# A change to a kernel

A Trainium2 kernel in raw Bass. Each change is traced through the code before it is run; then its result is given, and at the end why.

## The inputs

From the reference program:

~~~python
kernel_name = 'mk_cond_resid_d4_seqx_r4_8c9947'
~~~

The reference program's inputs, by name, type and shape:

~~~text
x: float32 [16, 256, 256]
cond_1024: float32 [16, 256]
L0_cond_position: float32 [256, 4, 2]
L0_cond_mod_w: float32 [256, 768]
L0_cond_mod_b: float32 [768]
L0_cond_w_qkv: float32 [256, 768]
L0_cond_w_out: float32 [256, 256]
L0_cond_q_norm_w: float32 [16]
L0_cond_k_norm_w: float32 [16]
L1_cond_W_f: float32 [256, 256]
L1_cond_b_f: float32 [256]
L1_cond_W_i: float32 [256, 256]
L1_cond_b_i: float32 [256]
L1_cond_W_h: float32 [256, 256]
L1_cond_b_h: float32 [256]
L2_cond_gate_w: float32 [768, 4]
L2_cond_gate_b: float32 [4]
L2_cond_time_w: float32 [256, 8]
L2_cond_time_b: float32 [8]
L2_cond_ew1: float32 [4, 256, 1024]
L2_cond_eb1: float32 [4, 1024]
L2_cond_ew2: float32 [4, 1024, 256]
L2_cond_eb2: float32 [4, 256]
L2_cond_sw1: float32 [256, 1024]
L2_cond_sb1: float32 [1024]
L2_cond_sw2: float32 [1024, 256]
L2_cond_sb2: float32 [256]
L3_cond_Wx: float32 [256, 256]
L3_cond_Wh: float32 [256, 256]
L3_cond_b: float32 [256]
~~~

## The kernel

This version passes the check below. Parts that the changes do not touch are left out, as marked.

~~~python
import concourse.bass as bass
from concourse import mybir
from contextlib import ExitStack
P = 128
B, T, D = 16, 256, 256
DC = D // P
TC = T // P
HEADS, HD = 16, 16
HP = HEADS // 2
SLOT = 64
NE, F = 4, 1024
FC = F // P
# ... lines 13 to 17 left out
SMALL_AT, SMALL_W = {}, 0
# ... lines 19 to 21 left out
def later(b):
    return not isinstance(b, int) or b > 0
PRIMED = 1
class Steps:
    def __init__(self, eng, sem, base=0):
        self.eng, self.sem, self.base, self.n, self.last = eng, sem, base, 0, None
    def op(self, ins, sem=None, value=None):
        if sem is None:
            self.n += 1
            sem, value = self.sem, self.base + self.n
        ins.then_inc(sem, 1)
        self.last = (sem, value)
    def fence(self):
        self.eng.wait_ge(*self.last)
    def link(self, ins, sem=None, value=None):
# ... lines 37 to 69 left out
def build(nc, x_tok, x_dm, small_in, mod_w, w_qkv, w_out, w_fih, ew1, ew2, sw1, sw2, wx, wh, out):
# ... lines 71 to 73 left out
    def sb(stack, name, shape, dt=fp32):
        return stack.enter_context(nc.sbuf_tensor(name, shape, dt))
    def ps(stack, name, shape):
        return stack.enter_context(nc.psum_tensor(name, shape, fp32))
    def sem(stack, name):
        return stack.enter_context(nc.semaphore(name))
    with hold:
        XT = sb(hold, "XT", [P, DC, B, T])
# ... lines 82 to 88 left out
        def vec(name, a=None, z=None):
            at = SMALL_AT[name]
            width = dict(SMALL)[name]
            return small[:, at + (a or 0):at + (width if z is None else z)]
# ... lines 93 to 97 left out
def attention(nc, env):
    fp32, fp32r, ALU, ACT, AX = (env[k] for k in ("fp32", "fp32r", "ALU", "ACT", "AX"))
    sb, ps, sem, vec = (env[k] for k in ("sb", "ps", "sem", "vec"))
    XT, small, ident, silu, eps8 = (env[k] for k in ("XT", "small", "ident", "silu", "eps8"))
    int32 = mybir.dt.int32
    st = ExitStack()
    with st:
# ... lines 105 to 127 left out
        QT = sb(st, "QT", [P, 2, HP, T], fp32r)
        KT = sb(st, "KT", [P, 2, HP, T], fp32r)
# ... lines 130 to 167 left out
        def await_full(eng, r, kind, j=0):
            eng.wait_ge(full[bank_of(kind, j)], fills_before(r, kind, j) + 1)
        def await_read(eng, r, kind, j=0):
# ... lines 171 to 173 left out
        def evacuate_qk(eng, copy, r, par, j):
            dst = (QT, KT)[j // 4]
# ... lines 176 to 179 left out
        block = st.enter_context(nc.Block())
        @block.sync
        def _(sp):
            x_view = env["x_tok"].rearrange("b (c p) d -> p b c d", p=P)
            sp.dma_start(small[:, :], env["small_in"]).then_inc(small_in_s, 16)
            sp.dma_start(xn[:, 0:4], x_view[:, 0:4]).then_inc(x_in[0], 16)
            sp.dma_start(modw[:], env["mod_w"].rearrange("(c p) n -> p c n", p=P)).then_inc(modw_in, 16)
            sp.dma_start(wqkv[:], env["w_qkv"].rearrange("(c p) n -> p c n", p=P)).then_inc(w_in, 16)
            for q in range(1, 4):
                sp.dma_start(xn[:, 4 * q:4 * q + 4], x_view[:, 4 * q:4 * q + 4]).then_inc(x_in[q], 16)
            sp.dma_start(wout[:], env["w_out"].rearrange("(c p) n -> p c n", p=P)).then_inc(xT_in, 16)
            for c in range(DC):
                sp.dma_start(XT[:, c], env["x_dm"][c * P:(c + 1) * P]).then_inc(xT_in, 16)
            later = env["later_loaded"]
            sp.dma_start(env["wfih_sb"][:], env["w_fih"].rearrange("(c p) n -> p c n", p=P)).then_inc(later, 16)
            sp.dma_start(env["wx_sb"][:], env["wx"].rearrange("(c p) n -> p c n", p=P)).then_inc(later, 16)
            sp.dma_start(env["wh_sb"][:], env["wh"].rearrange("(c p) n -> p c n", p=P)).then_inc(later, 16)
            def one(r, par):
                if has(r, 1):
                    await_read(sp, r, "max_rows")
                    for s in range(2):
                        row = SLOT * s + 3 * HD
                        sp.dma_start(QT[row:row + 1, 1 - par].bitcast(fp32), mT[s * HP:(s + 1) * HP, :].bitcast(fp32))\
                            .then_inc(max_moved, 16)
            rounds(sp, one)
            sp.wait_ge(max_moved, 32 * B)
        @block.gpsimd
        def _(pool):
# ... lines 208 to 242 left out
        def _(act):
            act.wait_ge(small_in_s, 16)
            nc.scalar.activation(sig[:].rearrange("p c b -> p (c b)"), vec("cond"), ACT.Sigmoid).then_inc(sig_ready, 1)
            def modulate(b):
# ... lines 247 to 252 left out
                for c in range(DC):
                    i = nc.scalar.activation(hT[:, c], pA[:, 0, c * T:(c + 1) * T], ACT.Identity,
                                             bias=modT[:, c, bass.ds(b, 1)], scale=modT[:, DC + c, bass.ds(b, 1)])
# ... lines 256 to 299 left out
        def _(dve):
# ... lines 301 to 346 left out
            w2 = vec("qk_w").rearrange("p (q e) -> p q e", q=2)
# ... lines 348 to 358 left out
            PREP, OUT = 13, 2
            norms_at = s.n
            NORMS = 2 * 4 * TC + 1 + 11 + 1
            def one(r, par):
                nonlocal s
                if isinstance(r, int):
                    done = norms_at + PREP * min(r + 2, B) + OUT * max(r - 1, 0) + (3 * NORMS if r > -1 else 0)
                else:
                    done = norms_at + PREP * (r + 2) + OUT * (r - 1) + 3 * NORMS
# ... lines 368 to 373 left out
                for kind, j, ahead in FILLS:
# ... lines 375 to 389 left out
                    elif kind == "norm_rows":
# ... lines 391 to 396 left out
                        nc.vector.tensor_tensor(o[:, j].rearrange("p (h e) -> p h e", e=HD), heads[:, :, 0:HD],
                                                rden[:, j].unsqueeze(2).broadcast_to([P, HEADS, HD]), ALU.mult).then_inc(free[k], 1)
                    elif kind == "project":
                        await_full(dve, r, kind, j)
                        dve.wait_ge(xT_in, 48)
                        for c in range(DC):
                            xv = XT[:, c, bass.ds(r - 1, 1)].rearrange("p o t -> p (o t)")
# ... lines 404 to 415 left out
            def root_of_squares(b, done):
# ... lines 417 to 425 left out
                nc.vector.tensor_tensor(y[:].rearrange("p t q h e -> p (t q h) e"), qk_psum,
                                        rs[:].unsqueeze(2).broadcast_to([P, TC * 2 * HEADS, HD]), ALU.mult).then_inc(y_ready, 1)
# ... lines 428 to 440 left out
        def _(pe):
# ... lines 442 to 473 left out
            def rows_of_qk(r, j):
                bank, done = filling(r, "qk_rows", j)
# ... lines 476 to 480 left out
                i.then_inc(done, 1)
            def one(r, par):
                def scores_max(h):
                    lo, g = SLOT * (h % 2), h // 2
                    bank, done = filling(r, "scores_max", h)
# ... lines 486 to 488 left out
                    i.then_inc(done, 1)
                def scores(h):
                    lo, g = SLOT * (h % 2), h // 2
                    bank, done = filling(r, "scores", h)
# ... lines 493 to 495 left out
                    i.then_inc(done, 1)
                def values(h):
                    await_read(pe, r, "scores", h)
                    lo, g = 2 * HD * (h % 4), h // 4
# ... lines 500 to 515 left out
                for kind, j, ahead in FILLS:
# ... lines 517 to 532 left out
                    elif kind == "max_rows":
                        bank, done = filling(r, kind)
# ... lines 535 to 537 left out
                        i.then_inc(done, 1)
# ... lines 539 to 543 left out
                    elif kind == "norm_rows":
                        bank, done = filling(r, kind, j)
# ... lines 546 to 549 left out
                        i.then_inc(done, 1)
                    elif kind == "out_rows":
                        bank, done = filling(r, kind)
# ... lines 553 to 558 left out
                        i.then_inc(done, 1)
                    else:
                        bank, done = filling(r, "project")
# ... lines 562 to 567 left out
                        i.then_inc(done, 1)
            rounds(pe, one)
def recurrence(nc, env):
    fp32, ALU, ACT = (env[k] for k in ("fp32", "ALU", "ACT"))
    sb, ps, sem, vec = (env[k] for k in ("sb", "ps", "sem", "vec"))
    XT, eps8, wfih = (env[k] for k in ("XT", "eps8", "wfih_sb"))
    N = 2 * T
    st = ExitStack()
    with st:
# ... lines 577 to 587 left out
        dve_step, pool_step, act_step = (sem(st, n) for n in ("dve_step2", "pool_step2", "act_step2"))
        zeros_ready = sem(st, "zeros_ready")
        products, gates, summed, inverse, normed, log_ready, cum, scales, hid_ready, added, mult_done, run_done = (
            [sem(st, f"{n}{u}") for u in range(2)] for n in
            ("products", "gates", "summed", "inverse", "normed", "log_ready", "cum", "scales", "hid_ready", "added",
             "mult_done", "run_done"))
        block = st.enter_context(nc.Block())
        PAIRS = B // 2
        @block.sync
        def _(sp):
            for pair in (gates, cum, normed, log_ready, hid_ready, scales, added):
                for signal in pair:
                    sp.sem_inc(signal, PRIMED)
        @block.tensor
        def _(pe):
            pe.wait_ge(env["later_loaded"], 48)
            def unit(p, u):
                pe.wait_ge(gates[u], PRIMED + 2 * p)
                pe.wait_ge(cum[u], PRIMED + 2 * p)
                for g in range(3):
                    for c in range(DC):
                        i = nc.tensor.matmul(pg[u][:, g], wfih[:, c, g * D + u * P:g * D + (u + 1) * P],
                                             XT[:, c, bass.ds(2 * p, 2)], start=(c == 0), stop=(c == DC - 1))
                i.then_inc(products[u], 1)
            with pe.Fori(0, PAIRS) as p:
                unit(p, 0)
                unit(p, 1)
# ... lines 615 to 629 left out
        def _(act):
            def first(p, u):
                act.wait_ge(products[u], p + 1)
                act.wait_ge(normed[u], PRIMED + 2 * p)
                act.wait_ge(log_ready[u], PRIMED + p)
                nc.scalar.activation(fg[:, u], pg[u][:, 0], ACT.Sigmoid, bias=vec("b_f", u, u + 1)).then_inc(gates[u], 1)
                nc.scalar.activation(ig[:, u], pg[u][:, 1], ACT.Sigmoid, bias=vec("b_i", u, u + 1)).then_inc(gates[u], 1)
            def second(p, u):
                act.wait_ge(normed[u], PRIMED + 2 * p + 1)
                nc.scalar.activation(fg[:, u], fg[:, u], ACT.Ln, bias=eps8[:, 0:1]).then_inc(log_ready[u], 1)
            def third(p, u):
                act.wait_ge(cum[u], PRIMED + 2 * p + 2)
                act.wait_ge(hid_ready[u], PRIMED + p)
                for j in range(2):
                    nc.scalar.activation(scaling[:, u, j * T:(j + 1) * T], logs[:, u, j, 0:T], ACT.Exp,
                                         bias=logs[:, u, j, T:T + 1], scale=-1.0).then_inc(act_step, 1)
                nc.scalar.activation(decay[:, u].rearrange("p (j t) -> p j t", j=2), logs[:, u, :, 1:T + 1], ACT.Exp).then_inc(scales[u], 1)
            flow(act, first, second, third)
        @block.gpsimd
        def _(pool):
            def first(p, u):
                pool.wait_ge(gates[u], PRIMED + 2 * p + 2)
                s = Steps(pool, pool_step, 2 * p + u)
                s.link(nc.gpsimd.tensor_tensor(total[:, u], fg[:, u], ig[:, u], ALU.add))
                nc.gpsimd.tensor_tensor(total[:, u], total[:, u], eps8[:, 0:1].broadcast_to([P, N]), ALU.add).then_inc(summed[u], 1)
            def second(p, u):
                pool.wait_ge(inverse[u], p + 1)
                nc.gpsimd.tensor_tensor(fg[:, u], fg[:, u], inv[:, u], ALU.mult).then_inc(normed[u], 1)
                nc.gpsimd.tensor_tensor(ig[:, u], ig[:, u], inv[:, u], ALU.mult).then_inc(normed[u], 1)
            def third(p, u):
                pool.wait_ge(hid_ready[u], PRIMED + p + 1)
                pool.wait_ge(products[1], p + 1)
                xv = XT[:, u, bass.ds(2 * p, 2)]
                nc.gpsimd.tensor_tensor(xv, xv, hid[:, u].rearrange("p (j t) -> p j t", j=2), ALU.add).then_inc(added[u], 1)
            flow(pool, first, second, third)
        @block.vector
        def _(dve):
# ... lines 667 to 669 left out
            def first(p, u):
                dve.wait_ge(summed[u], p + 1)
                dve.wait_ge(normed[u], PRIMED + 2 * p)
                nc.vector.reciprocal(inv[:, u], total[:, u]).then_inc(inverse[u], 1)
            def second(p, u):
                dve.wait_ge(log_ready[u], PRIMED + p + 1)
                dve.wait_ge(normed[u], PRIMED + 2 * p + 2)
                dve.wait_ge(scales[u], PRIMED + p)
                nc.vector.scalar_tensor_tensor(out=new[:, u], in0=pg[u][:, 2], scalar=vec("b_h", u, u + 1), in1=ig[:, u],
                                               op0=ALU.add, op1=ALU.mult).then_inc(dve_step, 1)
                for j in range(2):
                    nc.vector.tensor_tensor_scan(logs[:, u, j, 1:T + 1], fg[:, u, j * T:(j + 1) * T], zeros[:], 0.0,
                                                 ALU.add, ALU.add).then_inc(cum[u], 1)
            def third(p, u):
                dve.wait_ge(scales[u], PRIMED + p + 1)
                dve.wait_ge(added[u], PRIMED + p)
# ... lines 686 to 688 left out
                for j in range(2):
                    nc.vector.tensor_tensor_scan(hid[:, u, j * T:(j + 1) * T], new[:, u, j * T:(j + 1) * T], zeros[:], 0.0,
                                                 ALU.add, ALU.add).then_inc(run_done[u], 1)
# ... lines 692 to 699 left out
JOBS = {
# ... lines 701 to 706 left out
CH = 16
NCH = T // CH
def experts(nc, env):
    fp32, fp32r, ALU, ACT, AX = (env[k] for k in ("fp32", "fp32r", "ALU", "ACT", "AX"))
    sb, ps, sem, vec = (env[k] for k in ("sb", "ps", "sem", "vec"))
    XT, silu = env["XT"], env["silu"]
    st = ExitStack()
    with st:
        xhi = sb(st, "xhi", [P, DC, B, T], fp32r)
        xlo = sb(st, "xlo", [P, DC, B, T], fp32r)
        w1 = sb(st, "w1", [P, 2, 2, DC, F], fp32r)
        w2 = sb(st, "w2", [P, 2, 2, FC, D], fp32r)
        g = sb(st, "g", [P, 2, 2 * T])
        ghi = sb(st, "ghi", [P, 2, 2 * T], fp32r)
        glo = sb(st, "glo", [P, 2, 2 * T], fp32r)
        dve_step, pool_step = sem(st, "dve_step3"), sem(st, "pool_step3")
        w_split = sem(st, "w_split")
        up_done, gelu_done, hi_done, lo_done, down_done = ([sem(st, f"{n}{q}") for q in range(2)] for n in
                                                           ("up_done", "gelu_done", "hi_done", "lo_done", "down_done"))
        y_free = sem(st, "y_free")
# ... lines 727 to 731 left out
        def up(pe, ph, buf, f, xs, n):
            out = []
            for c in range(DC):
                w = [w1[:, buf, k, c, f * P:(f + 1) * P] for k in range(2)]
                out += products(pe, ph[f % 2][:, 0:n], w[0], w[1], xhi[:, c][xs], xlo[:, c][xs], c == 0, c == DC - 1)
            return out
        def down(pe, py, buf, f, n):
            out = []
            for m in range(DC):
                w = [w2[:, buf, k, f, m * P:(m + 1) * P] for k in range(2)]
                out += products(pe, py[:, m, 0:n], w[0], w[1], ghi[:, f % 2, 0:n], glo[:, f % 2, 0:n], f == 0, f == FC - 1)
            return out
        def split_hidden(dve, f, m, n):
            q = f % 2
            dve.wait_ge(gelu_done[q], m + 1)
            dve.wait_ge(down_done[q], m)
            nc.vector.tensor_copy(ghi[:, q, 0:n], g[:, q, 0:n]).then_inc(hi_done[q], 1)
            dve.wait_ge(hi_done[q], m + 1)
            nc.vector.tensor_tensor(glo[:, q, 0:n], g[:, q, 0:n], ghi[:, q, 0:n].bitcast(fp32), ALU.subtract).then_inc(lo_done[q], 1)
        def gelu(act, ph, bias, f, m, n):
            q = f % 2
            act.wait_ge(up_done[q], m + 1)
            act.wait_ge(lo_done[q], m)
            nc.scalar.activation(g[:, q, 0:n], ph[q][:, 0:n], ACT.Gelu_apprx_tanh, bias=bias).then_inc(gelu_done[q], 1)
        with ExitStack() as routed:
# ... lines 757 to 762 left out
            ones = sb(routed, "ones", [P, P])
            earlier = sb(routed, "earlier", [P, NE, NE])
# ... lines 765 to 771 left out
            ph = [ps(routed, f"ph{q}", [P, 512]) for q in range(2)]
            py = [ps(routed, f"py{q}", [P, DC, 512]) for q in range(2)]
            pgate = ps(routed, "pgate", [P, B * NE])
            ptime = ps(routed, "ptime", [P, 2 * NE * B])
            raw_in1, raw_in2, raw_used1, raw_used2, hi_copied = (sem(routed, n) for n in
                                                                 ("raw_in1", "raw_in2", "raw_used1", "raw_used2", "hi_copied"))
            gate_in, gate_mm, exp_in, exp_done, x_hi, x_split, tables = (
                sem(routed, n) for n in ("gate_in", "gate_mm", "exp_in", "exp_done", "x_hi", "x_split", "tables"))
            w_used = sem(routed, "w_used")
            block = routed.enter_context(nc.Block())
            ROUNDS = 4
            @block.sync
            def _(sp):
                for signal in up_done + gelu_done + hi_done + lo_done + down_done + [y_free]:
                    sp.sem_inc(signal, PRIMED)
                for e in range(NE + 1):
                    a, b = (env["ew1"][e], env["ew2"][e]) if e < NE else (env["sw1"], env["sw2"])
                    if e > 0:
                        sp.wait_ge(raw_used1, 2 * e)
                    sp.dma_start(raw1[:], a.rearrange("(c p) f -> p c f", p=P)).then_inc(raw_in1, 16)
                    if e > 0:
                        sp.wait_ge(raw_used2, 2 * e)
                    sp.dma_start(raw2[:], b.rearrange("(c p) d -> p c d", p=P)).then_inc(raw_in2, 16)
            @block.gpsimd
            def _(pool):
                nc.gpsimd.memset(ones[:], 1.0).then_inc(tables, 1)
                nc.gpsimd.memset(earlier[:], 0.0).then_inc(tables, 1)
                pool.wait_ge(tables, 2)
                for e in range(1, NE):
                    nc.gpsimd.memset(earlier[:, e, 0:e], 1.0).then_inc(tables, 1)
                def split_weights(e):
                    for w, raw, arrived, used in ((w1, raw1, raw_in1, raw_used1), (w2, raw2, raw_in2, raw_used2)):
                        pool.wait_ge(arrived, 16 * (e + 1))
                        if e >= 2:
                            pool.wait_ge(w_used, e - 1)
                        nc.gpsimd.tensor_copy(w[:, e % 2, 0], raw[:]).then_inc(used, 1)
                        pool.wait_ge(used, 2 * e + 1)
                        nc.gpsimd.tensor_tensor(w[:, e % 2, 1], raw[:], w[:, e % 2, 0].bitcast(fp32), ALU.subtract).then_inc(used, 1)
                    pool.wait_ge(raw_used1, 2 * e + 2)
                    pool.wait_ge(raw_used2, 2 * e + 2)
                    pool.sem_inc(w_split, 1)
                split_weights(0)
                for c in range(DC):
                    pool.wait_ge(x_hi, c + 1)
                    nc.gpsimd.tensor_tensor(xlo[:, c], XT[:, c], xhi[:, c].bitcast(fp32), ALU.subtract).then_inc(x_split, 1)
                for e in range(1, NE + 1):
                    split_weights(e)
            @block.scalar
            def _(act):
                act.wait_ge(exp_in, 1)
                nc.scalar.activation(lg[:], lg[:], ACT.Exp).then_inc(exp_done, 1)
                for e in range(NE):
                    with act.Fori(0, ROUNDS) as i:
                        for s in range(2):
                            _, nb, t0, t1, _, _ = JOBS[e][s]
                            for f in range(FC):
                                m = PRIMED + ((e * ROUNDS * 2 + s) * FC + f) // 2 + i * FC
                                gelu(act, ph, vec("eb1", e * FC + f, e * FC + f + 1), f, m, nb * (t1 - t0))
            @block.vector
            def _(dve):
                s = Steps(dve, dve_step)
                for c in range(DC):
                    nc.vector.tensor_copy(xhi[:, c], XT[:, c]).then_inc(x_hi, 1)
# ... lines 835 to 859 left out
                nc.vector.tensor_tensor(lg[:], lg[:], red[:].unsqueeze(2).broadcast_to([P, B, NE]), ALU.subtract).then_inc(exp_in, 1)
# ... lines 861 to 869 left out
                s.link(nc.vector.tensor_tensor(eq[:], eq[:], earlier[:].unsqueeze(1).broadcast_to([P, B, NE, NE]), ALU.mult))
                s.link(nc.vector.tensor_tensor(gt[:], gt[:], eq[:], ALU.add))
                s.link(nc.vector.reduce_sum(we[:], gt[:], AX.X))
                s.link(nc.vector.tensor_scalar(we[:], we[:], 1.5, None, ALU.is_lt))
                s.link(nc.vector.tensor_tensor(we[:], we[:], lg[:], ALU.mult))
                s.link(nc.vector.reduce_sum(red[:], we[:], AX.X))
                s.link(nc.vector.tensor_scalar(red[:], red[:], 1e-8, None, ALU.add))
                s.link(nc.vector.reciprocal(red[:], red[:]))
                s.link(nc.vector.tensor_tensor(we[:], we[:], red[:].unsqueeze(2).broadcast_to([P, B, NE]), ALU.mult))
                for n in range(4):
                    for k, seen in enumerate(KEPT):
                        if n >= len(seen):
                            continue
                        e = seen[n]
                        for c in range(DC):
                            bias = vec("eb2", e * DC + c, e * DC + c + 1)
                            if n == 0:
                                s.op(nc.vector.tensor_scalar(bt[:, c, :, k], we[:, :, e], bias, vec("sb2", c, c + 1), ALU.mult, ALU.add))
                            else:
                                s.op(nc.vector.scalar_tensor_tensor(out=bt[:, c, :, k], in0=we[:, :, e], scalar=bias,
                                                                    in1=bt[:, c, :, k], op0=ALU.mult, op1=ALU.add))
                    s.fence()
                dve.wait_ge(x_split, DC)
                for c in range(DC):
                    for k, (a, z) in enumerate(SEG):
                        s.op(nc.vector.tensor_tensor(XT[:, c, :, a:z], XT[:, c, :, a:z],
                                                     bt[:, c, :, k:k + 1].broadcast_to([P, B, z - a]), ALU.add))
                s.fence()
                at = s.n
                for e in range(NE):
                    each = sum(job[1] for job in JOBS[e])
                    with dve.Fori(0, ROUNDS) as i:
                        done = 0
                        for s_ in range(2):
                            b0, nb, t0, t1, k0, k1 = JOBS[e][s_]
                            n = nb * (t1 - t0)
                            for f in range(FC):
                                m = PRIMED + ((e * ROUNDS * 2 + s_) * FC + f) // 2 + i * FC
                                split_hidden(dve, f, m, n)
                            dve.wait_ge(down_done[(FC - 1) % 2], m + 1)
                            for b in range(nb):
                                xv = XT[:, :, bass.ds(4 * i + (b0 + b), 1), k0:k1].rearrange("p c o t -> p c (o t)")
                                y0 = b * (t1 - t0) + k0 - t0
                                ins = nc.vector.scalar_tensor_tensor(
                                    out=xv, in0=py[s_][:, :, y0:y0 + k1 - k0],
                                    scalar=we[:].rearrange("p b e -> p e b")[:, e, bass.ds(4 * i + (b0 + b), 1)], in1=xv,
                                    op0=ALU.mult, op1=ALU.add)
                                ins.then_inc(y_free if b == nb - 1 else dve_step, 1)
                    dve.wait_ge(y_free, PRIMED + 2 * (e + 1) * ROUNDS)
            @block.tensor
            def _(pe):
                pe.wait_ge(gate_in, 1)
                pe.wait_ge(tables, 1)
                for k in range(3 * DC):
                    nc.tensor.matmul(pgate[:], ones[:], prod[:, k].rearrange("p b e -> p (b e)"), start=(k == 0), stop=(k == 3 * DC - 1))
                for k in range(DC):
                    i = nc.tensor.matmul(ptime[:], ones[:], prod2[:, k].rearrange("p b e -> p (b e)"), start=(k == 0), stop=(k == DC - 1))
                i.then_inc(gate_mm, 1)
                pe.wait_ge(x_split, DC)
                for e in range(NE):
                    pe.wait_ge(w_split, e + 1)
                    with pe.Fori(0, ROUNDS) as i:
                        for s in range(2):
                            b0, nb, t0, t1, _, _ = JOBS[e][s]
                            n, xs = nb * (t1 - t0), (slice(None), bass.ds(4 * i + b0, nb), slice(t0, t1))
                            def issue(ops, done):
                                for o in ops:
                                    ins = o()
                                ins.then_inc(done, 1)
                            for f in range(FC + 1):
                                if f < FC:
                                    m = PRIMED + ((e * ROUNDS * 2 + s) * FC + f) // 2 + i * FC
                                    pe.wait_ge(gelu_done[f % 2], m)
                                    issue(up(pe, ph, e % 2, f, xs, n), up_done[f % 2])
                                if f > 0:
                                    m = PRIMED + ((e * ROUNDS * 2 + s) * FC + f - 1) // 2 + i * FC
                                    pe.wait_ge(lo_done[(f - 1) % 2], m + 1)
                                    if f == 1:
                                        prior = 2 * (e * ROUNDS + i) + s - 1
                                        pe.wait_ge(y_free, PRIMED + (prior if not (e == 0 and s == 0) else 2 * i))
                                    issue(down(pe, py[s], e % 2, f - 1, n), down_done[(f - 1) % 2])
                    pe.wait_ge(down_done[1], PRIMED + (e + 1) * ROUNDS * FC)
# ... lines 952 to 1077 stand in the diff
           L1_cond_b_h, L2_cond_gate_w, L2_cond_gate_b, L2_cond_time_w, L2_cond_time_b, L2_cond_ew1, L2_cond_eb1,
           L2_cond_ew2, L2_cond_eb2, L2_cond_sw1, L2_cond_sb1, L2_cond_sw2, L2_cond_sb2, L3_cond_Wx, L3_cond_Wh,
           L3_cond_b):
    import numpy as np
    import concourse.bacc as bacc
    from concourse import mybir as mb
    from concourse.bass_utils import run_bass_kernel_spmd
    def columns(v):
        return np.reshape(np.asarray(v), (-1, P)).T
    def rows(w):
        w = np.asarray(w)
        return w.reshape(-1, P, w.shape[-1]).transpose(1, 0, 2).reshape(P, -1)
    def everywhere(*vs):
        v = np.concatenate([np.ravel(np.asarray(v)) for v in vs])
        return np.broadcast_to(v, (P, v.size))
    parts = {
        "mod_b": columns(L0_cond_mod_b), "b_f": columns(L1_cond_b_f), "b_i": columns(L1_cond_b_i),
        "b_h": columns(L1_cond_b_h), "eb1": columns(L2_cond_eb1), "sb1": columns(L2_cond_sb1),
        "eb2": columns(L2_cond_eb2), "sb2": columns(L2_cond_sb2), "rnn_b": columns(L3_cond_b),
        "cond": rows(np.asarray(cond_1024).T), "qk_w": everywhere(L0_cond_q_norm_w, L0_cond_k_norm_w),
        "gate_b": everywhere(L2_cond_gate_b), "time_b": everywhere(L2_cond_time_b), "gate_w": rows(L2_cond_gate_w),
        "time_w": rows(L2_cond_time_w), "pos": rows(np.asarray(L0_cond_position).reshape(T, ROT)), "rnn_b_row": everywhere(L3_cond_b),
    }
    xs = np.asarray(x)
    arrays = {
        "x_tok": xs, "x_dm": xs.transpose(2, 0, 1), "small": np.concatenate([parts[n] for n, _ in SMALL], axis=1),
        "mod_w": L0_cond_mod_w, "w_qkv": L0_cond_w_qkv, "w_out": L0_cond_w_out,
        "w_fih": np.concatenate([np.asarray(w).T for w in (L1_cond_W_f, L1_cond_W_i, L1_cond_W_h)], axis=1),
        "ew1": L2_cond_ew1, "ew2": L2_cond_ew2, "sw1": L2_cond_sw1, "sw2": L2_cond_sw2, "wx": L3_cond_Wx, "wh": L3_cond_Wh,
    }
    arrays = {n: np.ascontiguousarray(a) for n, a in arrays.items()}
    nc = bacc.Bacc("TRN2", target_bir_lowering=False, num_devices=1)
    args = [nc.dram_tensor("in_" + n, arrays[n].shape, mb.dt.from_np(arrays[n].dtype), kind="ExternalInput").ap() for n in _INS]
# ... lines 1111 to 1115 stand in the diff
~~~

## The check

Each version is built for the chip and then run in the instruction-level simulator with its race detector on. The run must end, and the outputs must be finite and agree with the reference within bounds. A version can fail by a data race, a semaphore race, a deadlock, NaN or inf, wrong values, a read of memory that it has not written, or a refusal by the build. The simulator fills memory that was never written with NaN and refuses most reads of bytes that still belong to an earlier tile.

## Change 1, to the kernel above

~~~diff
--- before.py
+++ after.py
@@ -952,126 +952,203 @@
                     pe.sem_inc(w_used, 1)
         shared_and_rnn(nc, env, locals())
 def shared_and_rnn(nc, env, ex):
-    fp32, ALU, ACT = (env[k] for k in ("fp32", "ALU", "ACT"))
+    fp32, fp32r, ALU, ACT = (env[k] for k in ("fp32", "fp32r", "ALU", "ACT"))
     sb, ps, sem, vec = (env[k] for k in ("sb", "ps", "sem", "vec"))
     XT, wx, wh, out = (env[k] for k in ("XT", "wx_sb", "wh_sb", "out"))
-    up, down, gelu, split_hidden = (ex[k] for k in ("up", "down", "gelu", "split_hidden"))
-    up_done, gelu_done, lo_done, down_done = (ex[k] for k in ("up_done", "gelu_done", "lo_done", "down_done"))
+    xhi, xlo, w1, w2 = (ex[k] for k in ("xhi", "xlo", "w1", "w2"))
     N = B * CH
     BUF = NE % 2
-    EACH = 2 * FC * 6 // CH
-    M0 = PRIMED + NE * 4 * FC
+    QD = 4
+    QW = P // QD
+    RING = 3
+    EACH = 7
+    PAIRS = CH // 2
     st = ExitStack()
     with st:
-        hs = sb(st, "hs", [P, 2, CH, DC, B])
-        staged = sb(st, "staged", [P, 2, DC, B, CH])
-        ones = sb(st, "ones_row", [1, N])
-        ph = [ps(st, f"phs{q}", [P, 512]) for q in range(2)]
+        hs = sb(st, "hs", [P, 2, CH, DC, 2 * B])
+        preT = sb(st, "preT", [P, 2, DC * 2 * B])
+        xc = sb(st, "xc", [P, 2, DC, CH, B])
+        staged = sb(st, "staged", [P, 2, CH, DC, B])
+        row1 = sb(st, "row1", [P, 2 * B])
+        g = sb(st, "gs", [P, RING, N])
+        ghi = sb(st, "ghis", [P, RING, N], fp32r)
+        glo = sb(st, "glos", [P, RING, N], fp32r)
+        ph = [ps(st, f"phs{q}", [P, 512]) for q in range(RING)]
         py = ps(st, "pys", [P, DC, 512])
-        pr = [ps(st, f"pr{q}", [P, DC, 512 // B, B]) for q in range(2)]
-        ones_set, half_added, x_ready, step_done, tanh_done = (
-            sem(st, n) for n in ("ones_set", "half_added", "x_ready", "step_done", "tanh_done"))
+        pr = [ps(st, f"pr{q}", [P, 512]) for q in range(2)]
+        steps = [t[:, 0:DC * QW] for t in pr]
+        zeroed, row1_set, h_ready, step_done, pre_ready, half_added, x_ready = (
+            sem(st, n) for n in ("zeroed", "row1_set", "h_ready", "step_done", "pre_ready", "half_added", "x_ready"))
+        up_ok, gelu_ok, hi_ok, lo_ok, down_ok = (sem(st, n) for n in ("up_ok", "gelu_ok", "hi_ok", "lo_ok", "down_ok"))
         staged_done, out_done = ([sem(st, f"{n}{s}") for s in range(2)] for n in ("staged_done", "out_done"))
         block = st.enter_context(nc.Block())
-        def chunk_loop(eng, chunk, recur, last):
+        def quad(w, j):
+            return w.rearrange("p (k q) -> p k q", q=P)[:, :, QW * j:QW * (j + 1)]
+        def up_slot(f):
+            ends = 6 * (f + 1) if f < 3 else 12 * f - 6
+            return (ends - 1) // EACH
+        def half(k):
+            return slice(B * (k % 2), B * (k % 2) + B)
+        def chunk_loop(eng, chunk, tail):
             chunk(0, 0, None)
             with eng.Fori(0, NCH // 2 - 1) as i:
                 chunk(2 * i + 1, 1, i)
                 chunk(2 * i + 2, 0, i)
             chunk(NCH - 1, 1, NCH // 2 - 1)
-            for k in range(CH):
-                recur(NCH // 2 - 1, 1, k)
-            last(NCH // 2 - 1, 1)
-        def steps_by(f):
-            return 0 if f < 0 else CH // FC // 2 if f == 0 else CH // FC * f if f < FC else CH
+            tail(NCH // 2 - 1, 1)
         @block.tensor
         def _(pe):
             def recur(q, s, k):
-                pe.wait_ge(tanh_done, PRIMED + CH * (2 * q + s) + k)
+                pe.wait_ge(h_ready, CH * (2 * q + s) + k + 1)
                 prev = hs[:, s, k - 1] if k > 0 else hs[:, 1 - s, CH - 1]
-                for m in range(DC):
-                    for c in range(DC):
-                        i = nc.tensor.matmul(pr[s][:, m, k], wh[:, c, m * P:(m + 1) * P], prev[:, c],
-                                             start=False, stop=(c == DC - 1), skip_group_check=True)
+                dst = steps[k // 2 % 2].rearrange("p (k q) -> p k q", q=QW)
+                for c in range(DC):
+                    for j in range(QD):
+                        i = nc.tensor.matmul(dst[QW * j:QW * (j + 1)], prev[:, c], quad(wh[:, c], j), start=False, stop=(c == DC - 1), skip_group_check=True)
                 i.then_inc(step_done, 1)
+            def drive(s, p):
+                dst = steps[p % 2].rearrange("p (k q) -> p k q", q=QW)
+                for j in range(QD):
+                    nc.tensor.matmul(dst[QW * j:QW * (j + 1)], row1[:], quad(vec("rnn_b_row"), j), start=True, stop=False,
+                                     skip_group_check=True)
+                for c in range(DC):
+                    for j in range(QD):
+                        nc.tensor.matmul(dst[QW * j:QW * (j + 1)], xc[:, s, c, 2 * p:2 * p + 2].rearrange("p t b -> p (t b)"), quad(wx[:, c], j),
+                                         start=False, stop=False, skip_group_check=True)
+            def ffn(c, xs):
+                for n in range(FC + 2):
+                    if n < FC:
+                        pe.wait_ge(gelu_ok, FC * c + n + 1)
+                        for k in range(DC):
+                            whi, wlo = (w1[:, BUF, v, k, n * P:(n + 1) * P] for v in range(2))
+                            dst = ph[n % RING][:, 0:N]
+                            nc.tensor.matmul(dst, whi, xhi[:, k][xs], start=(k == 0), stop=False)
+                            yield
+                            nc.tensor.matmul(dst, whi, xlo[:, k][xs], start=False, stop=False)
+                            yield
+                            i = nc.tensor.matmul(dst, wlo, xhi[:, k][xs], start=False, stop=(k == DC - 1))
+                            if k == DC - 1:
+                                i.then_inc(up_ok, 1)
+                            yield
+                    if n >= 2:
+                        f = n - 2
+                        pe.wait_ge(lo_ok, FC * c + f + RING + 1)
+                        if f == 0 and later(c):
+                            pe.wait_ge(x_ready, c)
+                        hi, lo = ghi[:, f % RING], glo[:, f % RING]
+                        for m in range(DC):
+                            whi, wlo = (w2[:, BUF, v, f, m * P:(m + 1) * P] for v in range(2))
+                            dst = py[:, m, 0:N]
+                            nc.tensor.matmul(dst, whi, hi, start=(f == 0), stop=False)
+                            yield
+                            nc.tensor.matmul(dst, whi, lo, start=False, stop=False)
+                            yield
+                            i = nc.tensor.matmul(dst, wlo, hi, start=False, stop=(f == FC - 1))
+                            if m == DC - 1:
+                                i.then_inc(down_ok, 1)
+                            yield
             def chunk(c, s, q):
-                xs = (slice(None), slice(0, B), bass.ds(CH * c, CH))
-                steps = list(range(CH))
-                def spread(ops, done):
-                    for n, o in enumerate(ops):
-                        ins = o()
-                        if n == len(ops) - 1:
-                            ins.then_inc(done, 1)
-                        if n % EACH == EACH - 1 and q is not None:
-                            recur(q, 1 - s, steps.pop(0))
-                for f in range(FC + 1):
-                    if f < FC:
-                        pe.wait_ge(gelu_done[f % 2], M0 + c * (FC // 2) + f // 2)
-                        spread(up(pe, ph, BUF, f, xs, N), up_done[f % 2])
-                    if f > 0:
-                        pe.wait_ge(lo_done[(f - 1) % 2], M0 + c * (FC // 2) + (f - 1) // 2 + 1)
-                        if f == 1:
-                            pe.wait_ge(x_ready, c)
-                        spread(down(pe, py, BUF, f - 1, N), down_done[(f - 1) % 2])
-                assert q is None or not steps
+                work = ffn(c, (slice(None), slice(0, B), bass.ds(CH * c, CH)))
+                for k in range(CH):
+                    if q is not None:
+                        recur(q, 1 - s, k)
+                        if k % 2 == 0 and k // 2 + 1 < PAIRS:
+                            drive(1 - s, k // 2 + 1)
+                    for _ in range(EACH):
+                        next(work, None)
                 pe.wait_ge(x_ready, c + 1)
-                for m in range(DC):
-                    dst = pr[s][:, m, 0:CH].rearrange("p t b -> p (t b)")
-                    nc.tensor.matmul(dst, vec("rnn_b_row")[0:1, m * P:(m + 1) * P], ones[:, :], start=True, stop=False)
-                    for k in range(DC):
-                        nc.tensor.matmul(dst, wx[:, k, m * P:(m + 1) * P],
-                                         XT[:, k, :, bass.ds(CH * c, CH)].rearrange("p b t -> p t b"), start=False, stop=(k == DC - 1))
-            pe.wait_ge(ones_set, 2)
-            chunk_loop(pe, chunk, recur, lambda r, s: None)
+                drive(s, 0)
+            def tail(q, s):
+                for k in range(CH):
+                    recur(q, s, k)
+                    if k % 2 == 0 and k // 2 + 1 < PAIRS:
+                        drive(s, k // 2 + 1)
+            pe.wait_ge(row1_set, 1)
+            chunk_loop(pe, chunk, tail)
         @block.scalar
         def _(act):
             def recur(q, s, k):
-                act.wait_ge(step_done, CH * (2 * q + s) + k + 1)
+                act.wait_ge(pre_ready, CH * (2 * q + s) + k + 1)
                 if k == 0:
-                    act.wait_ge(staged_done[s], PRIMED + q)
-                nc.scalar.activation(hs[:, s, k], pr[s][:, :, k], ACT.Tanh).then_inc(tanh_done, 1)
+                    act.wait_ge(staged_done[s], 2 * PRIMED + 2 * q)
+                nc.scalar.activation(hs[:, s, k, :, half(k + 1)], preT[:, k % 2].rearrange("p (c b) -> p c b", c=DC)[:, :, half(k)],
+                                     ACT.Tanh).then_inc(h_ready, 1)
             def chunk(c, s, q):
-                for f in range(FC + 1):
+                for k in range(CH):
                     if q is not None:
-                        for k in range(steps_by(f - 1), steps_by(f)):
-                            recur(q, 1 - s, k)
-                    if f < FC:
-                        gelu(act, ph, vec("sb1", f, f + 1), f, M0 + c * (FC // 2) + f // 2, N)
-            chunk_loop(act, chunk, recur, lambda r, s: None)
+                        recur(q, 1 - s, k)
+                    for f in range(FC):
+                        if up_slot(f) == k:
+                            act.wait_ge(up_ok, FC * c + f + 1)
+                            act.wait_ge(lo_ok, FC * c + f + 1)
+                            nc.scalar.activation(g[:, f % RING], ph[f % RING][:, 0:N], ACT.Gelu_apprx_tanh,
+                                                 bias=vec("sb1", f, f + 1)).then_inc(gelu_ok, 1)
+            def tail(q, s):
+                for k in range(CH):
+                    recur(q, s, k)
+            chunk_loop(act, chunk, tail)
         @block.vector
         def _(dve):
-            nc.vector.memset(ones[:, :], 1.0).then_inc(ones_set, 1)
-            nc.vector.tensor_copy(hs[:, 1, CH - 1], vec("cond").rearrange("p (c b) -> p c b", c=DC)).then_inc(ones_set, 1)
+            dve.wait_ge(zeroed, 1)
+            nc.vector.tensor_copy(hs[:, 1, CH - 1, :, half(0)], vec("cond").rearrange("p (c b) -> p c b", c=DC)).then_inc(h_ready, 1)
+            def recur(q, s, k):
+                dve.wait_ge(step_done, CH * (2 * q + s) + k + 1)
+                nc.vector.transpose(preT[:, k % 2], steps[k // 2 % 2]).then_inc(pre_ready, 1)
+            def split(c, f):
+                dve.wait_ge(gelu_ok, FC * c + f + RING + 1)
+                dve.wait_ge(down_ok, FC * c + f + 1)
+                nc.vector.tensor_copy(ghi[:, f % RING], g[:, f % RING]).then_inc(hi_ok, 1)
+                dve.wait_ge(hi_ok, FC * c + f + 1)
+                nc.vector.tensor_tensor(glo[:, f % RING], g[:, f % RING], ghi[:, f % RING].bitcast(fp32), ALU.subtract).then_inc(lo_ok, 1)
+            def chunk(c, s, q):
+                for k in range(CH):
+                    if q is not None:
+                        recur(q, 1 - s, k)
+                    for f in range(FC):
+                        if up_slot(f) + 1 == k:
+                            split(c, f)
+                    if k == CH - 2:
+                        dve.wait_ge(down_ok, FC * (c + 1) + RING)
+                        dve.wait_ge(staged_done[s], 2 * PRIMED + (0 if q is None else 2 * q + 2 * (1 - s)))
+                        for m in range(DC):
+                            i = nc.vector.tensor_tensor(xc[:, s, m].rearrange("p t b -> p b t"), XT[:, m, :, bass.ds(CH * c, CH)],
+                                                        py[:, m, 0:N].rearrange("p (b t) -> p b t", b=B), ALU.add)
+                            i.then_inc(half_added if m == 0 else x_ready, 1)
+            def tail(q, s):
+                for k in range(CH):
+                    recur(q, s, k)
+            chunk_loop(dve, chunk, tail)
+        @block.gpsimd
+        def _(pool):
+            nc.gpsimd.memset(hs[:], 0.0).then_inc(zeroed, 1)
+            nc.gpsimd.memset(row1[:], 0.0).then_inc(zeroed, 1)
+            pool.wait_ge(zeroed, 2)
+            nc.gpsimd.memset(row1[0:1, :], 1.0).then_inc(row1_set, 1)
             def stage(q, s):
-                r = 2 * q + s
-                dve.wait_ge(tanh_done, PRIMED + CH * (r + 1))
-                dve.wait_ge(out_done[s], PRIMED + 16 * q)
-                nc.vector.tensor_tensor(staged[:, s], XT[:, :, :, bass.ds(CH * r, CH)],
-                                        hs[:, s].rearrange("p t c b -> p c b t"), ALU.add).then_inc(staged_done[s], 1)
-            def chunk(c, s, q):
-                for f in range(FC):
-                    split_hidden(dve, f, M0 + c * (FC // 2) + f // 2, N)
-                dve.wait_ge(down_done[(FC - 1) % 2], M0 + c * (FC // 2) + FC // 2)
-                for m in range(DC):
-                    xv = XT[:, m, :, bass.ds(CH * c, CH)]
-                    i = nc.vector.tensor_tensor(xv, xv, py[:, m, 0:N].rearrange("p (b t) -> p b t", b=B), ALU.add)
-                    i.then_inc(half_added if m == 0 else x_ready, 1)
-                if q is not None:
-                    stage(q, 1 - s)
-            chunk_loop(dve, chunk, lambda r, s, k: None, stage)
+                pool.wait_ge(h_ready, CH * (2 * q + s + 1) + 1)
+                pool.wait_ge(out_done[s], 16 * PRIMED + 16 * q)
+                for e in range(2):
+                    nc.gpsimd.tensor_tensor(staged[:, s, e::2], xc[:, s, :, e::2].rearrange("p c t b -> p t c b"),
+                                            hs[:, s, e::2, :, half(e + 1)], ALU.add).then_inc(staged_done[s], 1)
+            with pool.Fori(0, NCH // 2) as i:
+                stage(i, 0)
+                stage(i, 1)
         @block.sync
         def _(sp):
+            for s in range(2):
+                sp.sem_inc(staged_done[s], 2 * PRIMED)
+                sp.sem_inc(out_done[s], 16 * PRIMED)
+            for signal in (gelu_ok, lo_ok, down_ok):
+                sp.sem_inc(signal, RING)
             def send(q, s):
-                c = 2 * q + s
-                sp.wait_ge(staged_done[s], PRIMED + q + 1)
-                sp.dma_start(out[bass.ds(c, 1)].rearrange("o p n -> p (o n)"), staged[:, s].rearrange("p c b t -> p (c b t)")).then_inc(out_done[s], 16)
-            for signal in [tanh_done] + staged_done + out_done:
-                sp.sem_inc(signal, PRIMED)
+                sp.wait_ge(staged_done[s], 2 * PRIMED + 2 * q + 2)
+                sp.dma_start(out[bass.ds(2 * q + s, 1)].rearrange("o p n -> p (o n)"), staged[:, s].rearrange("p t c b -> p (t c b)"))\
+                    .then_inc(out_done[s], 16)
             with sp.Fori(0, NCH // 2) as i:
                 send(i, 0)
                 send(i, 1)
             for s in range(2):
-                sp.wait_ge(out_done[s], PRIMED + 16 * (NCH // 2))
+                sp.wait_ge(out_done[s], 16 * PRIMED + 16 * (NCH // 2))
 _INS = ["x_tok", "x_dm", "small", "mod_w", "w_qkv", "w_out", "w_fih", "ew1", "ew2", "sw1", "sw2", "wx", "wh"]
 def kernel(x, cond_1024, L0_cond_position, L0_cond_mod_w, L0_cond_mod_b, L0_cond_w_qkv, L0_cond_w_out,
            L0_cond_q_norm_w, L0_cond_k_norm_w, L1_cond_W_f, L1_cond_b_f, L1_cond_W_i, L1_cond_b_i, L1_cond_W_h,
@@ -1111,5 +1188,5 @@
     out = nc.dram_tensor("out_dm", (NCH, P, DC * B * CH), mb.dt.float32, kind="ExternalOutput").ap()
     build(nc, *args, out)
     r = run_bass_kernel_spmd(nc, [{"in_" + n: a for n, a in arrays.items()}], core_ids=[0])
-    o = np.asarray(r.results[0]["out_dm"]).reshape(NCH, P, DC, B, CH)
-    return np.ascontiguousarray(o.transpose(3, 0, 4, 2, 1).reshape(B, T, D))
+    o = np.asarray(r.results[0]["out_dm"]).reshape(NCH, P, CH, DC, B)
+    return np.ascontiguousarray(o.transpose(4, 0, 2, 3, 1).reshape(B, T, D))
~~~

### Trace

1. The diff, hunk by hunk.
- Header: `fp32r` joins the unpacking. The shared `up`, `down`, `gelu` and `split_hidden` and their semaphores give way to `xhi, xlo, w1, w2` used directly. New constants are QD=4, QW=32, RING=3 and PAIRS=8, and EACH becomes 7.
- Buffers: `hs` doubles its last dim to 32. `preT`, `xc`, `row1`, `gs`, `ghis`, `glos` are new, `staged` is reordered and `ones_row` goes. PSUM holds `phs0..2`, `pys` (2 banks) and `pr0, pr1`.
- Semaphores: `h_ready`, `pre_ready`, `up_ok`, `gelu_ok`, `hi_ok`, `lo_ok`, `down_ok`, `zeroed`, `row1_set`; `staged_done` and `out_done` are primed with 2 and 16.
- PE: batch-major recurrence in four column tiles, `drive`, and an `ffn` generator cut into slots of 7 matmuls.
- ACT: tanh from `preT`, gelu placed by `up_slot`. DVE: 32x32 transposes, splits, and `xc` = XT + py. Pool: memsets and `stage`. SP: priming and `send`. Host: output reshape.

2. Layout. `dst[QW*j:QW*(j+1)]` receives, at row b and column (k,q), the feature 128k+32j+q. The VectorE transpose works on 32x32 blocks, so `preT[32j+q, 32k+b]` is that feature at partition 32j+q, chunk k. `half(k)` picks rows 0-15 for even k. Step k writes `half(k + 1)`, the half that step k+1 uses. `cond` goes to `half(0)` of `hs[:, 1, CH-1]`, which step 0 reads, and the other halves are zeroed by the memset behind `zeroed`. The values agree.

3. Can `drive` overwrite a bank still being read? Drive p is issued after recur k=2p-2, which waits for h_{2p-3}. That tanh waited for `pre_ready` of transpose 2p-3, the last reader of bank p%2. For p=1, k=0, the wait CH*r+1 includes step 15 of the previous segment. `drive(s, 0)` goes to bank 0 while step 15 uses bank 1. An odd recur in the same bank waits for the tanh of the even step. No bank conflict.

4. Accumulation bits. `start=True` with output rows 32j to 32j+31 clears one quadrant of one bank. The Trainium skill's page on PSUM gives exactly that zero region, so the four tiles do not disturb each other. Later matmuls with `start=False` add over the same columns.

5. `h_ready`: cond gives 1, each tanh 1. Recur (r,k) waits 16r+k+1, exactly the previous state; for r=15,k=15 that is 256. `stage` waits 16(r+1)+1, the end of its segment.

6. Ring by local f: slots 0,1,2,0,1,2,0,1. Does f=0 of the next chunk meet f=6, only two items back? `gelu_ok >= FC*c+n+1` alone covers only item n-3. PE has however passed `lo_ok` for f=7 before the generator ended: 96 yields fit in 16*7=112 calls. Thus every old gelu and lo is done before the next up. ACT's f=0 gelu follows that up through `up_ok`. DVE has waited `down_ok >= 8(c+1)+3` at k=14. The suspicion closes.

7. Slot order. Ups end in slots 0,1,2,4,5,7,9,11; splits run at 1,2,3,5,6,8,10,12; downs start in 2,4,6,7,9,11,12,12. The tight one is f=7: PE waits in slot 12 on DVE's split at k=12, which follows transpose 12, and PE issued recur 12 at the head of that slot. Split 4 at k=6 needs down 1, which ends in slot 5. At k=14 all downs lie in slots up to 13. No cycle.

8. `staged_done`: ACT at k=0 waits 2+2q, that is q earlier stages of this parity. DVE before `xc[s]` waits 2+2i for chunk 2i+1 and 2+2i+2 for chunk 2i+2, both the stage of segment c-2. PE's drives of segment c-2 precede the `step_done` that DVE has already met. Pool waits for `out_done` before overwriting `staged`.

9. Priming. SP primes `staged_done[s]` before `out_done[s]`, and pool waits on the latter, so pool's increments follow. `gelu_ok`, `lo_ok`, `down_ok` are primed in that order: ACT's first gelu needs `lo_ok >= 1`, DVE's first lo needs `down_ok >= 1`. No mixed increments. `zeroed >= 1` is met by the `hs` memset, issued first on pool; the passing `tables` wait has the same form and relies on the completion of in-order pool instructions. Output: (NCH,P,CH,DC,B) transposed (4,0,2,3,1) is batch, chunk, t, feature, so it matches.

10. PSUM: 3+2+2 = 7 banks of 8. SBUF, in bytes per partition, since `shared_and_rnn` is called inside `experts`' `st`, after `routed` closes:
- `xhi`, `xlo`, `w1`, `w2`: 4*32768 = 131072.
- old `g`, `ghi`, `glo`, still allocated: 12288.
- `XT`: 32768; `wx`, `wh`: 4096; `wfih_sb` 2*768*4 = 6144.
- new: `hs` 8192, `preT` 512, `xc` 4096, `staged` 4096, `row1` 128, three rings 9216, together 26240.
The sum is 212608. `small` adds at least 1024 for `rnn_b_row` and about 1.8 KB in all: 213.6 to 214.4 KB, before `ident` and `silu`.

11. The Trainium skill's SBUF page leaves about 208 KiB usable, 212992 bytes, after the descriptor scratch. The old shared phase took 9216 where the new takes 26240, so it fitted. Does `routed` contradict the limit? Its `raw1` and `raw2` take 16384 and its small tables several KB, roughly 22 to 23 KB, which still fits just below. The lines allocating `wfih_sb` are left out. It is filled during attention through `env`, and the only stack printed in `build` is `hold`, which stays open through this phase. Were it freed earlier, about 208.2 KB plus small tables would fit. The new rings are separate from the still allocated 12288 bytes, so nothing offsets them.

12. Weighing: ordering, banks, counts and values all close. The riskiest access there, the ring wrap at the chunk edge, closes on the `lo_ok` wait for f=7. What remains is the SBUF total, which with the printed buffers and `wfih_sb` in `hold` exceeds 212992 by one to two KB. That would be met at build time, before any run. The forecast is a refusal for space, with real doubt over the unseen allocation.

Verdict before the run: the build refuses it (chance of passing: 45 in 100).

### Result

The version passed the check. It also gave the right result on a Trainium2 chip.

## Why change 1 passed

A near version failed with a data race:

~~~text
PsumBankConflict: PSUM bank conflict (core 0): DVE READ(pr0) and the earlier PE WRITE(pr0) both use PSUM bank 5, partitions 0-31, and nothing orders them: the earlier instruction is PE instruction #5837 and engine DVE is only synchronized with PE instructions through #5832.
Prior Instruction I-6376 :  PE Matmult out=[dt.float32@pr0_set+64:[[512, 32], [1, 64]]] in=[dt.float32@wx_sb_set+256:[[512, 128], [128, 2], [1, 32]], dt.float32@xc_set+288:[[1024, 128], [1, 32]]] start_tensor_calc=False stop_tensor_calc=False tile_size=(128, 32) tile_position=(0, 0) 
[cut]
~~~

From that version to this one (the hunks that bear on the fault; one other is left out):

~~~diff
--- before.py
+++ after.py
@@ -977,4 +977,5 @@
         py = ps(st, "pys", [P, DC, 512])
         pr = [ps(st, f"pr{q}", [P, 512]) for q in range(2)]
+        steps = [t[:, 0:DC * QW] for t in pr]
         zeroed, row1_set, h_ready, step_done, pre_ready, half_added, x_ready = (
             sem(st, n) for n in ("zeroed", "row1_set", "h_ready", "step_done", "pre_ready", "half_added", "x_ready"))
@@ -1001,22 +1002,18 @@
                 pe.wait_ge(h_ready, CH * (2 * q + s) + k + 1)
                 prev = hs[:, s, k - 1] if k > 0 else hs[:, 1 - s, CH - 1]
-                at = DC * QW * (k // 2)
+                dst = steps[k // 2 % 2].rearrange("p (k q) -> p k q", q=QW)
                 for c in range(DC):
                     for j in range(QD):
-                        i = nc.tensor.matmul(pr[s][QW * j:QW * (j + 1), at:at + DC * QW].rearrange("p (k q) -> p k q", q=QW),
-                                             prev[:, c], quad(wh[:, c], j), start=False, stop=(c == DC - 1), skip_group_check=True)
+                        i = nc.tensor.matmul(dst[QW * j:QW * (j + 1)], prev[:, c], quad(wh[:, c], j), start=False, stop=(c == DC - 1), skip_group_check=True)
                 i.then_inc(step_done, 1)
             def drive(s, p):
-                at = DC * QW * p
+                dst = steps[p % 2].rearrange("p (k q) -> p k q", q=QW)
+                for j in range(QD):
+                    nc.tensor.matmul(dst[QW * j:QW * (j + 1)], row1[:], quad(vec("rnn_b_row"), j), start=True, stop=False,
+                                     skip_group_check=True)
                 for c in range(DC):
                     for j in range(QD):
-                        nc.tensor.matmul(pr[s][QW * j:QW * (j + 1), at:at + DC * QW].rearrange("p (k q) -> p k q", q=QW),
-                                         xc[:, s, c, 2 * p:2 * p + 2].rearrange("p t b -> p (t b)"), quad(wx[:, c], j),
+                        nc.tensor.matmul(dst[QW * j:QW * (j + 1)], xc[:, s, c, 2 * p:2 * p + 2].rearrange("p t b -> p (t b)"), quad(wx[:, c], j),
                                          start=False, stop=False, skip_group_check=True)
-            def bias(s):
-                for j in range(QD):
-                    nc.tensor.matmul(pr[s][QW * j:QW * (j + 1), :].rearrange("p (n k q) -> p n k q", n=PAIRS, q=QW), row1[:],
-                                     quad(vec("rnn_b_row"), j).unsqueeze(1).broadcast_to([P, PAIRS, DC, QW]),
-                                     start=True, stop=False, skip_group_check=True)
             def ffn(c, xs):
                 for n in range(FC + 2):
@@ -1099,6 +1094,5 @@
             def recur(q, s, k):
                 dve.wait_ge(step_done, CH * (2 * q + s) + k + 1)
-                at = DC * QW * (k // 2)
-                nc.vector.transpose(preT[:, k % 2], pr[s][:, at:at + DC * QW]).then_inc(pre_ready, 1)
+                nc.vector.transpose(preT[:, k % 2], steps[k // 2 % 2]).then_inc(pre_ready, 1)
             def split(c, f):
                 dve.wait_ge(gelu_ok, FC * c + f + RING + 1)
~~~

The place most likely to break is the PE write into a bank that DVE is still transposing. `dst = steps[p % 2]` and `steps[k // 2 % 2]` keep it right. After `recur` k with k even, PE issues `drive` for pair k//2+1, which lands in the other bank from transpose k. That bank's last reader is transpose k-1. `recur` k waits on `h_ready` for tanh k-1, which waited on `pre_ready` from that transpose. `drive(s, 0)` writes bank 0, while steps 14 and 15 use bank 1.

The near version put every pair of a segment in one bank, `pr[s]`, at column `at = DC * QW * p`. Its message names a PE write at `pr0_set+64` with input `xc_set+288`: offset 64 is pair 1, and 288 = 256 + 32 is c=1, p=1, in the j=0 tile. Counting consecutively, #5832 fits the last matmul of `recur` 0 and #5837 the fifth matmul of `drive(0, 1)`. The DVE read is likely the transpose of step 0.

The rule is in the message and on the PSUM skill page: two engines need ordering per bank and quadrant, even at disjoint columns. The page adds that the chip raises `PSUM_COLLISION`.

The trace in hindsight. Steps 10 to 12 went wrong. Step 3 had already closed the real risk correctly. The listed buffers do add up to 212608 bytes, but that includes 6144 for `wfih_sb`, placed in `hold` only because "the only stack printed in `build` is `hold`". Its allocation is not printed. Step 11 itself noted that without it the sum is about 208.2 KB, below 212992, and step 12 still forecast a refusal. It also treated the page's "≈208 KiB" as an exact limit.

Of the three weights counted on `later_loaded`, the printed code shows `shared_and_rnn` unpacking only `wx_sb` and `wh_sb`, with `wfih_sb` read in `recurrence`. So the excess depended on an assumption, and no total could be formed. The pass shows that this assumption or that limit was wrong, not which.

Step 9 closed the `zeroed` wait partly because the passing `tables` wait looks alike. The better ground is that each Q7 core runs its queue in order, so the `hs` memset completes before the `row1` memset.

To carry over. When a recurrence writes the next inputs into PSUM while another engine reads the current ones, check that the two land in different banks or are ordered by a wait; disjoint columns of one bank and quadrant do not suffice.
